# A change to a kernel

A Trainium2 kernel in raw Bass. Each change is traced through the code before it is run; then its result is given, and at the end why.

## The inputs

From the reference program:

~~~python
kernel_name = 'mk_adaln_d1_jaxref_r8_92ca05'
_drawn_inputs = setup_inputs
def setup_inputs(seed: int=0):
    np.random.seed(seed)
    _w = jnp.asarray
    def _L0_attn_setup():
        import jax, jax.numpy as jnp
        import numpy as np
        D_MODEL = 128
        NUM_HEADS = 16
        HEAD_DIM = D_MODEL // NUM_HEADS
        key = jax.random.key(seed)
        ks = jax.random.split(key, 5)
        B, S = (1, 512)
        scale = 0.02
        return {'x': jax.random.normal(ks[0], (B, S, D_MODEL), dtype=jnp.float32), 'w_q': jax.random.normal(ks[1], (D_MODEL, D_MODEL), dtype=jnp.float32) * scale, 'w_k': jax.random.normal(ks[2], (D_MODEL, D_MODEL), dtype=jnp.float32) * scale, 'w_v': jax.random.normal(ks[3], (D_MODEL, D_MODEL), dtype=jnp.float32) * scale, 'w_o': jax.random.normal(ks[4], (D_MODEL, D_MODEL), dtype=jnp.float32) * scale}
    _L0_attn_in = _L0_attn_setup()
    def _L0_ffn_setup():
        import jax, jax.numpy as jnp
        import numpy as np
        SL, BS, HS, FF, E, TOPK = (256, 2, 128, 512, 8, 2)
        key = jax.random.key(seed)
        ks = jax.random.split(key, 6)
        T = SL * BS
        x = jax.random.normal(ks[0], (SL, BS, HS), jnp.float32)
        scores = jax.random.uniform(ks[1], (T, E), jnp.float32)
        expert_weights = jax.random.uniform(ks[2], (T, TOPK), jnp.float32)
        expert_indices = jax.random.randint(ks[3], (T, TOPK), 0, E, jnp.int32)
        w1 = jax.random.normal(ks[4], (E, HS, FF), jnp.float32) * (1.0 / np.sqrt(HS))
        w2 = jax.random.normal(ks[5], (E, FF, HS), jnp.float32) * (1.0 / np.sqrt(FF))
        bias = jnp.zeros((HS,), jnp.float32)
        return dict(x=x, scores=scores, expert_weights=expert_weights, expert_indices=expert_indices, w1=w1, w2=w2, bias=bias)
    _L0_ffn_in = _L0_ffn_setup()
    _L0_c = _w((lambda *s: np.random.randn(*s).astype(np.float32) * 0.05)(2, 128))
    _L0_wmod = _w((lambda *s: np.random.randn(*s).astype(np.float32) * 0.05)(128, 6 * 128) * 128 ** (-0.5))
    _d = {'L0_attn_x': _L0_attn_in['x'], 'L0_attn_w_q': _L0_attn_in['w_q'], 'L0_attn_w_k': _L0_attn_in['w_k'], 'L0_attn_w_v': _L0_attn_in['w_v'], 'L0_attn_w_o': _L0_attn_in['w_o'], 'L0_ffn_scores': _L0_ffn_in['scores'], 'L0_ffn_expert_weights': _L0_ffn_in['expert_weights'], 'L0_ffn_expert_indices': _L0_ffn_in['expert_indices'], 'L0_ffn_w1': _L0_ffn_in['w1'], 'L0_ffn_w2': _L0_ffn_in['w2'], 'L0_ffn_bias': _L0_ffn_in['bias'], 'L0_c': _L0_c, 'L0_wmod': _L0_wmod}
    _x0 = _d['L0_attn_x']
    _d['L0_attn_x'] = jax.random.normal(jax.random.fold_in(jax.random.key(seed), 1), (2, 1024, 128), dtype=_x0.dtype)
    del _x0
    return _d
def setup_inputs(seed=0):
    import zlib
    import numpy as np
    out = dict(_drawn_inputs(seed))
    spreads = {'L0_ffn_bias': (0.0, 0.317)}
    factors = {'L0_attn_w_q': 8.0, 'L0_attn_w_k': 8.0, 'L0_attn_w_v': 8.0, 'L0_attn_w_o': 8.0}
    for name, (base, spread) in spreads.items():
        noise = np.random.default_rng([zlib.crc32(name.encode()), seed]).standard_normal(out[name].shape)
        drawn = base * np.exp(spread * noise) if base else spread * noise
        out[name] = jnp.asarray(drawn.astype(out[name].dtype))
    for name, factor in factors.items():
        out[name] = (out[name] * factor).astype(out[name].dtype)
    return out
~~~

## The kernel

This version passes the check below. Parts that the changes do not touch are left out, as marked.

~~~python
from contextlib import ExitStack
import concourse.bass as bass
from concourse import mybir
F32 = mybir.dt.float32
BF16 = mybir.dt.bfloat16
I32 = mybir.dt.int32
ALU = mybir.AluOpType
ACT = mybir.ActivationFunctionType
AX = mybir.AxisListType
P = 128
EPS = 1e-5
def adaln_block(nc, x, w_q, w_k, w_v, w_o, expert_weights, expert_indices, w1, w2, bias, c, wmod, out):
    B, S, D = x.shape
    H, HD = 16, 8
    assert D == P and H * HD == D
    T = B * S
    NT = T // P
    TB = S // P
    CH = 512
    NCH = T // CH
    CT = CH // P
    E, _, FF = w1.shape
    FT, TOPK = expert_indices.shape
    assert FT == CH
    FB = FF // P
    PARTS = 3
    TERMS = 6
    ROWS = TERMS * HD
    MROWS = 2
    HG = 64
    QH = 4
    G = B * H // QH
    HALVES = S // CH
    U = G * HALVES
    SLOTS = 4
    KT = S // P
    VC = HD + 1
    SCALE = float(HD) ** -0.5
    XB = KT * QH
    MT = QH * CT
    CHAIN = 11
    RSQRT_BITS = 0x5F3759DF
    WARM = 40
    PRING = 4
    ctx = ExitStack()
    with ctx:
        def sb(name, shape, dt=F32):
            return ctx.enter_context(nc.sbuf_tensor(name, shape, dt))
        def sem(name):
            return ctx.enter_context(nc.semaphore(name))
        q_rows = nc.dram_tensor("q_rows", [B * H, ROWS, S], BF16).ap()
        k_rows = nc.dram_tensor("k_rows", [B * H, ROWS, S], BF16).ap()
        gate_rows = nc.dram_tensor("gate_rows", [E, FT], F32).ap()
        x_sb = sb("x_sb", [P, NT, D])
        xn = sb("xn", [P, NT, D])
# ... lines 56 to 59 left out
        wo_t = sb("wo_t", [P, B, D])
# ... lines 61 to 63 left out
        mod = sb("mod", [P, 6, B])
# ... lines 65 to 70 left out
        ident = sb("ident", [P, P])
        ident_b = sb("ident_b", [P, P], BF16)
        ones = sb("ones", [P, P])
        bn = sb("bn", [P, NT, 6])
        mv = sb("mv", [P, NT, 2])
        ve = sb("ve", [P, NT])
        sd = sb("sd", [P, NT])
        rs = sb("rs", [P, 4, NT])
# ... lines 79 to 82 left out
        q_buf = [sb(f"q_buf{n}", [P, 2, CH], BF16) for n in range(SLOTS)]
        k_buf = [sb(f"k_buf{n}", [P, QH, S], BF16) for n in range(2)]
# ... lines 85 to 90 left out
        probs = sb("probs", [P, PRING, QH, CH])
        o_sb = sb("o_sb", [P, CH])
        o_rec = sb("o_rec", [P, CT, QH])
        heads = sb("heads", [P, B, HALVES, CT, D])
        heads_t = sb("heads_t", [P, NCH, CH])
# ... lines 96 to 102 left out
        h2_t = sb("h2_t", [P, FT])
        w1_sb = [sb(f"w1_sb{n}", [P, FF]) for n in range(2)]
        w2_sb = [sb(f"w2_sb{n}", [P, FB, D]) for n in range(2)]
        act = sb("act", [P, 2, FT])
        acg = sb("acg", [P, 2, FT])
        y_t = sb("y_t", [P, FT])
        res = x_sb
        ps = ctx.enter_context(nc.psum_tensor("ps", [P, 8, 512], F32))
        row_scores = [ps[:, 0:2, :], ps[:, 2:4, :]]
        col_scores = [ps[:, 4, :], ps[:, 5, :]]
        acc = ps[:, 6, :]
        misc = ps[:, 7, :]
        names = ["c_in", "c_turned", "wts_in", "wo_in", "wmod_in", "small_in", "ident_made", "fills_made", "k_filled", "q_cleared", "v_ones", "ones_made", "ident_cleared", "part_low2",
# ... lines 116 to 133 left out
        out_rows = out.rearrange("b (t p) d -> p (b t) d", p=P)
        q_write = q_rows.rearrange("(b h) (d t) n -> b (h d) t n", b=B, t=TERMS)
        k_write = k_rows.rearrange("(b h) (d t) n -> b (h d) t n", b=B, t=TERMS)
        PROJ = [(0, 1, 4), (0, 0, 5), (1, 1, 0), (1, 0, 6), (2, 1, 5), (3, 1, 4), (2, 0, 5), (3, 0, 4)]
        NP0 = 4
        V_BANK = [7, 4, 6, 6]
        T_BANK = [2, 3, 6, 6]
        PIECES = {-21: ("turn", 3), -20: ("proj", 5), -19: ("proj", 6), -17: ("proj", 7), -16: ("value", 2),
                  -15: ("value", 3), -14: ("gates", 0), -13: ("clear", 0)}
        STEPS = SLOTS * KT
        def stream(i, q, lead):
            n = q + lead
            unit = i * SLOTS + n // KT
            if n < 0 or (type(unit) is int and unit >= U):
                return None
            return unit, n // KT % SLOTS, n % KT
        def start_of(i, q, lead):
            found = stream(i, q, lead)
            return found if found is not None and found[2] == 0 else None
        def pipeline(eng, step):
            for q in range(-LEAD_ROW, 0):
                step(0, q)
            with eng.Fori(0, U // SLOTS - 1) as i:
                for q in range(STEPS):
                    step(i, q)
            for q in range(STEPS):
                step(U // SLOTS - 1, q)
# ... lines 161 to 171 left out
        def load_q(eng, buf, g, half, first=False):
# ... lines 173 to 177 left out
        def load_k(eng, buf, g):
            for par in range(2):
                src = k_rows.rearrange("(g r two) w n -> g two w r n", r=2, two=2)[g, par]
                eng.dma_start(k_buf[buf][HG * par:HG * par + ROWS, par::2, :], src).then_inc(k_in[buf], 16)
        def stage_values(eng, buf, g):
            eng.dma_start(v_st[:, buf, :, :, :], v_all[:, g, :, :, :]).then_inc(v_in[buf], 16)
        def send_max_rows(eng, v_next, buf, pair):
            eng.wait_ge(s["m_copied"], 2 * v_next - 1 + pair)
            for par in range(2):
                eng.dma_start(q_buf[buf][HG * par + ROWS:HG * par + ROWS + MROWS, pair, :],
                              mrow_sb[pair][MROWS * par:MROWS * par + MROWS, :]).then_inc(
                                  s["m_rows_b" if pair else "m_rows_a"], 16)
        @block.sync
        def _(sp):
# ... lines 192 to 202 left out
            for n in range(2):
                for par in range(2):
                    sp.dma_start(k_buf[n][HG * par + ROWS:HG * par + ROWS + MROWS, par::2, :], one_rows[:, :, :]).then_inc(s["k_filled"], 16)
            for n in range(NP0 - 1):
                spill(sp, n, [(s["part_high"], n + 1), (s["part_mid"], n + 1), (s["part_low"], n + 1)])
            sp.wait_ge(spilled[1], 48)
            sp.wait_ge(s["q_cleared"], SLOTS + 1)
            load_q(sp, 0, 0, 0, first=True)
            sp.wait_ge(spilled[0], 48)
# ... lines 212 to 218 left out
            load_q(sp, 3, 1, 1, first=True)
            sp.wait_ge(s["v_made"], NT // 2)
            stage_values(sp, 0, 0)
            stage_values(sp, 1, 1)
            def step(i, q):
                if start_of(i, q, LEAD_MA):
                    u, t, _ = stream(i, q, LEAD_MA)
                    send_max_rows(sp, u + 1, t, 0)
                if start_of(i, q, LEAD_MB):
                    u, t, _ = stream(i, q, LEAD_MB)
                    send_max_rows(sp, u + 1, t, 1)
                if type(i) is int and q == -12:
                    for n in range(4, 8):
                        spill(sp, n, [(s["part_low2"], n - 3), None, None])
                    sp.wait_ge(s["gate_t_sb"], 1)
                    sp.dma_start(gate_rows[:, :], gate_t[:, :]).then_inc(s["gate_spilled"], 16)
                if q == -1:
                    for n in range(4, 8):
                        sp.wait_ge(spilled[n], 48)
                    sp.wait_ge(s["gate_spilled"], 16)
                    sp.dma_start(gate_b[:, :, :], gate_rows.rearrange("(o e) t -> o e t", o=1).to_broadcast([P, E, FT])).then_inc(s["gate_b_in"], 16)
                load = start_of(i, q, LEAD_LOAD)
                if load and not (type(load[0]) is int and load[0] < SLOTS):
                    u, t, _ = load
                    g = i * 2 + (q + LEAD_LOAD) // KT // 2
                    sp.wait_ge(s["col_mm"], (u - 3) * XB)
                    load_q(sp, t, g, t % 2)
                    if t % 2 == 0:
                        sp.wait_ge(s["col_mm"], (u - 2) * XB)
                        load_k(sp, t // 2, g)
                load = start_of(i, q, LEAD_LOAD_V)
                if load and load[1] % 2 == 0 and not (type(load[0]) is int and load[0] < SLOTS):
                    u, t, _ = load
                    sp.wait_ge(s["value_mm"], PRING + KT * (u - 2))
                    stage_values(sp, t // 2, i * 2 + (q + LEAD_LOAD_V) // KT // 2)
            pipeline(sp, step)
            w1_v = w1.rearrange("e k f -> k e f")
            w2_v = w2.rearrange("e (b p) d -> p e b d", p=P)
            for n in range(2):
                sp.dma_start(w1_sb[n][:, :], w1_v[:, n, :]).then_inc(s[f"w1_in{n}"], 16)
                sp.dma_start(w2_sb[n][:, :, :], w2_v[:, n, :, :]).then_inc(s[f"w2_in{n}"], 16)
            for n in range(1, NCH):
                sp.wait_ge(s["x1_made"], (n + 1) * CT)
                sp.dma_start(out_rows[:, n * CT:(n + 1) * CT, :], res[:, n * CT:(n + 1) * CT, :]).then_inc(s["stored"], 16)
            with sp.Fori(0, E // 2 - 1) as i:
                for n in range(2):
                    sp.wait_ge(s["ff1_mm"], (i * 2 + n + 1) * FB)
                    sp.dma_start(w1_sb[n][:, :], w1_v[:, i * 2 + n + 2, :]).then_inc(s[f"w1_in{n}"], 16)
                    sp.wait_ge(s["ff2_mm"], (i * 2 + n + 1) * FB)
                    sp.dma_start(w2_sb[n][:, :, :], w2_v[:, i * 2 + n + 2, :, :]).then_inc(s[f"w2_in{n}"], 16)
            sp.wait_ge(s["y_added"], CT)
            sp.dma_start(out_rows[:, 0:CT, :], res[:, 0:CT, :]).then_inc(s["stored"], 16)
            sp.wait_ge(s["stored"], 16 * NCH)
        @block.gpsimd
        def _(pool):
            pool.memset(ident[:, :], 0.0).then_inc(s["ident_cleared"], 1)
            pool.wait_ge(s["ident_cleared"], 1)
            pool.affine_select(out=ident[:, :], in_=ident[:, :], compare_op=ALU.not_equal, fill=1.0, base=0,
# ... lines 277 to 302 left out
            def step(i, q):
                if start_of(i, q, LEAD_MA):
                    split_max(stream(i, q, LEAD_MA)[0] + 1, 0)
                if start_of(i, q, LEAD_MB):
                    split_max(stream(i, q, LEAD_MB)[0] + 1, 1)
                piece, n = PIECES.get(q, (None, 0))
                if piece == "proj":
                    low2(n)
                if q == -10:
                    pool.wait_ge(s["gbb_tok_made"], 1)
                    pool.wait_ge(s["xn_made"], NT)
                    for n in range(CT, NT):
                        pool.tensor_tensor(x_sb[:, n, :], x_sb[:, n, :], gbb_tok[:, n // TB, :], ALU.add).then_inc(s["x_biased"], 1)
            pipeline(pool, step)
        @block.scalar
        def _(ac):
# ... lines 319 to 330 left out
            def high(n):
                chunk, is_k, bank = PROJ[n]
                ac.wait_ge(s["qk_mm"], n + 1)
                ac.activation(split[:, chunk, is_k, 0, :], ps[:, bank, :], ACT.Copy).then_inc(s["part_high"], 1)
# ... lines 335 to 359 left out
            def copy_max(pair, v_next):
                ac.wait_ge(s["m_turned"], 2 * v_next - 1 + pair)
                ac.activation(mrow_sb[pair][:, :], misc_b[0:2 * MROWS, :], ACT.Copy).then_inc(s["m_copied"], 1)
            def copy_acc(u_next):
                ac.wait_ge(s["value_mm"], PRING + KT * u_next)
                ac.activation(o_sb[:, :], acc, ACT.Copy).then_inc(s["acc_copied"], 1)
            misc_b = misc.bitcast(BF16)[:, 0:CH]
            def step(i, q):
                now = stream(i, q, LEAD_COL)
                for j in range(QH):
                    if now:
                        u, _, kt = now
                        if j == 0:
                            ac.wait_ge(s["value_mm"], KT * u + kt + 1)
                        ac.wait_ge(s["col_mm"], XB * u + kt * QH + j + 1)
                        ac.activation(probs[:, kt % PRING, j, :], col_scores[j % 2], ACT.Exp,
                                      scale=SCALE).then_inc(s["exp_done"], 1)
                    if j == 2 and start_of(i, q, LEAD_ACC):
                        copy_acc(stream(i, q, LEAD_ACC)[0] + 1)
                if start_of(i, q, LEAD_MA):
                    copy_max(0, stream(i, q, LEAD_MA)[0] + 1)
                if start_of(i, q, LEAD_MB):
                    copy_max(1, stream(i, q, LEAD_MB)[0] + 1)
                piece, n = PIECES.get(q, (None, 0))
                if piece == "turn":
                    modulate(n)
                if piece == "proj":
                    high(n)
                    mid(n)
                if piece == "value":
                    values(n)
                if piece == "gates":
                    ac.wait_ge(s["gates_turned"], 1)
                    ac.activation(gbb_tok[:, :, :], ps[:, 6, 0:B * D].rearrange("p (b d) -> p b d", b=B), ACT.Copy).then_inc(s["gbb_tok_made"], 1)
                    ac.activation(wo_t[:, :, :], ps[:, 6, B * D:2 * B * D].rearrange("p (b d) -> p b d", b=B), ACT.Copy).then_inc(s["wo_turned_sb"], 1)
                    ac.activation(o_rec[:, 0, 1:2], ident[:, 0:1], ACT.Copy).then_inc(s["exp_done"], 2)
            pipeline(ac, step)
            for n in range(NCH):
                ac.wait_ge(s["hd_turned"], n + 1)
                ac.activation(heads_t[:, n, :], ps[:, 4 + n % 2, :], ACT.Copy).then_inc(s["hd_sb"], 1)
            ac.wait_ge(s["xn2_turned"], 1)
            ac.activation(h2_t[:, :], ps[:, 6, :], ACT.Identity, bias=mod[:, 3, 0:1], scale=mod[:, 4, 0:1]).then_inc(s["h2_made"], 1)
            def gelus(i):
                for n in range(2 * FB):
                    g = i * 2 * FB + n
                    ac.wait_ge(s["ff1_mm"], g + 1)
                    ac.wait_ge(s["gated"], g + 1)
                    ac.activation(act[:, n % 2, :], ps[:, n % 2, :], ACT.Gelu).then_inc(s["gelu_done"], 1)
            with ac.Fori(0, E // 2) as i:
                gelus(i)
            ac.wait_ge(s["ff2_mm"], E * FB)
            ac.activation(y_t[:, :], ps[:, 2, :], ACT.Identity, bias=gbb[:, 0:1], scale=mod[:, 5, 0:1]).then_inc(s["y_sb"], 1)
        @block.vector
        def _(ve_):
            v = ve_
            def rstd_chain(a, b, var_sem, count, done, base):
                v.wait_ge(var_sem, count)
                y, half_bits = rs[:, 3, a:b], rs[:, 2, a:b].bitcast(I32)
                v.tensor_scalar(half_bits, ve[:, a:b].bitcast(I32), 1, None, ALU.logical_shift_right).then_inc(done, 1)
                v.wait_ge(done, base + 1)
                v.tensor_scalar(y.bitcast(I32), half_bits, -1, RSQRT_BITS, ALU.mult, ALU.add).then_inc(done, 1)
                for n in range(3):
                    v.wait_ge(done, base + 2 + 3 * n)
                    v.tensor_tensor(rs[:, 0, a:b], y, ve[:, a:b], ALU.mult).then_inc(done, 1)
                    v.wait_ge(done, base + 3 + 3 * n)
                    v.scalar_tensor_tensor(out=rs[:, 1, a:b], in0=rs[:, 0, a:b], scalar=-0.5, in1=y,
                                           op0=ALU.mult, op1=ALU.mult).then_inc(done, 1)
                    v.wait_ge(done, base + 4 + 3 * n)
                    v.scalar_tensor_tensor(out=y, in0=rs[:, 1, a:b], scalar=1.5, in1=y,
                                           op0=ALU.add, op1=ALU.mult).then_inc(done, 1)
                v.wait_ge(done, base + CHAIN)
# ... lines 431 to 442 left out
            def deviation(b):
                rstd_chain(b * TB, (b + 1) * TB, s["var_ready"], b + 1, s["rstd"], CHAIN * b)
            def normalised(b):
                for t in range(TB):
                    n = b * TB + t
                    v.tensor_scalar(xn[:, n, :], x_sb[:, n, :], mv[:, n, 0:1], rs[:, 3, n:n + 1],
                                    ALU.subtract, ALU.mult).then_inc(s["xn_made"], 1)
# ... lines 450 to 465 left out
            def modulation(n, a, b, one):
                v.wait_ge(s["mod_mm"], n + 1)
                v.tensor_copy(mod[:, a:b, :], ps[:, 1, a * B:b * B].rearrange("p (n b) -> p n b", b=B)).then_inc(s["mod_made"], 1)
                v.wait_ge(s["mod_made"], 2 * n + 1)
                v.tensor_scalar(mod[:, one, :], mod[:, one, :], 1.0, None, ALU.add).then_inc(s["mod_made"], 1)
            modulation(0, 0, 2, 1)
            statistics(1)
            def low(n):
                chunk, is_k, _ = PROJ[n]
                v.wait_ge(s["part_mid"], n + 1)
                v.tensor_tensor(split[:, chunk, is_k, 2, :], resid[:, n % 4, :], split[:, chunk, is_k, 1, :],
                                ALU.subtract).then_inc(s["part_low"], 1)
            residual(0)
            for n in range(NP0):
# ... lines 480 to 482 left out
            deviation(1)
            normalised(1)
            modulation(1, 2, 6, 4)
            v.memset(o_rec[:, 0, 0:1], 0.0).then_inc(s["max_done"], 2)
            v.tensor_scalar(sgn[:, :, :], mod[:, 2:6:3, :], 0.0, 2.0, ALU.is_ge, ALU.mult).then_inc(s["gates_made"], 1)
            v.scalar_tensor_tensor(out=mag[:, :, :], in0=mod[:, 2:6:3, :], scalar=-1.0, in1=mod[:, 2:6:3, :],
                                   op0=ALU.mult, op1=ALU.max).then_inc(s["gates_made"], 1)
            v.wait_ge(s["gates_made"], 2)
            v.tensor_scalar(mag[:, :, :], mag[:, :, :], 0.25, None, ALU.max).then_inc(s["gates_made"], 1)
            v.wait_ge(s["gates_made"], 3)
            v.scalar_tensor_tensor(out=mod[:, 2:6:3, :], in0=sgn[:, :, :], scalar=-1.0, in1=mag[:, :, :],
                                   op0=ALU.add, op1=ALU.mult).then_inc(s["gates_made"], 1)
            v.wait_ge(s["gates_made"], 4)
            v.wait_ge(s["wo_in"], 16)
            v.wait_ge(s["mod_made"], 4)
            for b in range(B):
                v.tensor_scalar(wo_g[:, b, :], w_nat[:, 3, :], mod[:, 2, b:b + 1], None, ALU.mult).then_inc(s["wo_made"], 1)
            v.wait_ge(s["small_in"], 48)
            v.tensor_scalar(gbb[:, :], mod[:, 5, :], bias_sb[:, 0:1], None, ALU.mult).then_inc(s["gbb_made"], 1)
            v.wait_ge(s["gbb_made"], 1)
            v.wait_ge(s["ones_made"], 1)
# ... lines 504 to 507 left out
            for e in range(E):
                v.scalar_tensor_tensor(out=hit[:, e, :, :], in0=idx_f[:, :, :], scalar=float(e), in1=ew[:, :, :],
                                       op0=ALU.is_equal, op1=ALU.mult).then_inc(s["gate_made"], 1)
            v.wait_ge(s["gate_made"], 1 + E)
            v.tensor_reduce(gate[:, :, :].rearrange("p t e -> p e t"), hit[:, :, :, :], AX.X, ALU.add).then_inc(s["gate_made"], 1)
            residual(NP0)
            def row_max(v_next, m):
                v.wait_ge(s["row_mm"], MT * (v_next - 1) + m + 1)
                j, t = m // CT, m % CT
                v.tensor_reduce(negmax[:, j // 2, t, j % 2:j % 2 + 1], row_scores[m % 2].rearrange("p a k -> p (a k)"),
                                AX.X, ALU.max, negate=True).then_inc(s["max_done"], 1)
            def normalise(u_next, b, quad, half):
                o = misc.rearrange("p (t j w) -> p t j w", t=CT, j=QH)
                v.wait_ge(s["o_turned"], u_next)
                v.reciprocal(o_rec[:, :, :], o[:, :, :, HD]).then_inc(s["o_rec_made"], 1)
                v.wait_ge(s["o_rec_made"], u_next)
                v.tensor_tensor(heads[:, b, half, :, bass.ds(quad * QH * HD, QH * HD)].rearrange("p t (j d) -> p t j d", j=QH), o[:, :, :, 0:HD],
                                o_rec[:, :, :].rearrange("p t (j o) -> p t j o", o=1).to_broadcast([P, CT, QH, HD]),
                                ALU.mult).then_inc(s["o_made"], 1)
            def step(i, q):
                now = stream(i, q, LEAD_ROW)
                piece, n = PIECES.get(q - 1, (None, 0))
                if piece == "proj":
                    residual(n)
                if piece == "gates":
                    v.wait_ge(s["gate_turned"], 1)
                    v.tensor_copy(gate_t[:, :], ps[0:E, 4, :]).then_inc(s["gate_t_sb"], 1)
                if piece == "clear":
                    v.wait_ge(s["wo_turned_sb"], 1)
                    v.memset(acc, 0.0).then_inc(s["value_mm"], PRING)
                if now:
                    for m in range(2 * now[2], 2 * now[2] + 2):
                        row_max(now[0] + 1, m)
                if start_of(i, q, 0):
                    u, t, _ = stream(i, q, 0)
                    normalise(u + 1, i // 2, i % 2 * 2 + t // 2, t % 2)
            pipeline(v, step)
            for n in range(NCH):
                v.wait_ge(s["proj_mm"], n + 1)
                if n == 1:
                    v.wait_ge(s["x_biased"], NT - CT)
                for t in range(CT):
                    v.tensor_tensor(res[:, n * CT + t, :], ps[:, n % 2, t * P:(t + 1) * P], x_sb[:, n * CT + t, :],
                                    ALU.add).then_inc(s["x1_made"], 1)
                if n == 0:
                    for t in range(CT):
                        v.wait_ge(s["x1_made"], t + 1)
                        v.bn_stats(bn[:, t, :], res[:, t, :]).then_inc(s["st2"], 1)
                    for t in range(CT):
                        v.wait_ge(s["st2"], t + 1)
                        v.bn_aggr(mv[:, t, :], bn[:, t, :]).then_inc(s["st2"], 1)
                    v.wait_ge(s["st2"], 2 * CT)
                    v.tensor_scalar(ve[:, 0:CT], mv[:, 0:CT, 1], EPS, None, ALU.add).then_inc(s["var2"], 1)
                    rstd_chain(0, CT, s["var2"], 1, s["rstd2"], 0)
                    for t in range(CT):
                        v.tensor_scalar(xn[:, t, :], res[:, t, :], mv[:, t, 0:1], rs[:, 3, t:t + 1],
                                        ALU.subtract, ALU.mult).then_inc(s["xn2"], 1)
            v.wait_ge(s["gate_b_in"], 16)
            v.tensor_copy(o_rec[:, 0, 0:1], ones[:, 0:1]).then_inc(s["gated"], 2)
            def gates(i):
                for n in range(2 * FB):
                    g = i * 2 * FB + n
                    v.wait_ge(s["gelu_done"], g + 1)
                    v.tensor_tensor(acg[:, n % 2, :], act[:, n % 2, :], gate_b[:, i * 2 + n // FB, :], ALU.mult).then_inc(s["gated"], 1)
            with v.Fori(0, E // 2) as i:
                gates(i)
            v.wait_ge(s["y_turned"], 1)
            for t in range(CT):
                v.tensor_tensor(res[:, t, :], ps[:, 3, t * P:(t + 1) * P], res[:, t, :], ALU.add).then_inc(s["y_added"], 1)
        @block.tensor
        def _(pe):
# ... lines 579 to 581 left out
            pe.wait_ge(s["c_in"], 16)
            pe.transpose(ps[:, 0, 384:384 + B], c_sb[:, :], ident[0:B, 0:B]).then_inc(s["c_turned"], 1)
            pe.wait_ge(s["wts_in"], 48)
            for n in range(3):
# ... lines 586 to 589 left out
            def modulation(a, b):
                for n in range(a, b):
                    mm = pe.matmul(ps[:, 1, n * B:(n + 1) * B], wmod_sb[:, n * D:(n + 1) * D], c_t[:, 3, :], start=True, stop=True)
                mm.then_inc(s["mod_mm"], 1)
# ... lines 594 to 623 left out
            def row_tile(i, q, m):
                u, buf, _ = stream(i, q, LEAD_ROW)
                j, t = m // CT, m % CT
                if m == 0:
                    loads = i + (q + LEAD_ROW) // STEPS + 1
                    pe.wait_ge(q_in[buf], 64 * loads - 32)
                    if q == -LEAD_ROW:
                        pe.wait_ge(s["k_filled"], 64)
                    if buf % 2 == 0:
                        pe.wait_ge(k_in[buf // 2], 32 * loads)
                pe.wait_ge(s["max_done"], MT * u + m + 1)
                for a in range(S // 512):
                    mm = pe.matmul(row_scores[m % 2][:, a, :], q_buf[buf][:, j // 2, t * P:(t + 1) * P],
                                   k_buf[buf // 2][:, j, a * 512:(a + 1) * 512], start=True, stop=True)
                mm.then_inc(s["row_mm"], 1)
            def col_tile(i, q, j):
                u, buf, kt = stream(i, q, LEAD_COL)
                if kt == 0 and j == 0:
                    pe.wait_ge(s["m_rows_a"], 32 * (u + 1))
                if kt == 0 and j == 2:
                    pe.wait_ge(s["m_rows_b"], 32 * (u + 1))
                pe.wait_ge(s["exp_done"], XB * u + kt * QH + j + 1)
                pe.matmul(col_scores[j % 2], k_buf[buf // 2][:, j, kt * P:(kt + 1) * P], q_buf[buf][:, j // 2, :],
                          start=True, stop=True).then_inc(s["col_mm"], 1)
            def turn_max(v_next, pair):
                pe.wait_ge(s["max_split"], 4 * v_next - 2 + 2 * pair)
                for t in range(CT):
                    mm = pe.transpose(misc_b[0:2 * MROWS, t * P:(t + 1) * P],
                                      mparts[:, pair, t, :, :].rearrange("p j w -> p (j w)"), ident_b[:, :])
                mm.then_inc(s["m_turned"], 1)
            def turn_out(u_next):
                pe.wait_ge(s["acc_copied"], u_next)
                for t in range(CT):
                    mm = pe.transpose(misc[:, t * P:(t + 1) * P], o_sb[:, t * P:(t + 1) * P], ident[:, :])
                mm.then_inc(s["o_turned"], 1)
            def value_tile(i, q):
                u, t, kt = stream(i, q, LEAD_VALUE)
                pe.wait_ge(s["exp_done"], 2 + XB * u + QH * (kt + 1))
                if kt == 0:
                    if t % 2 == 0:
                        pe.wait_ge(v_in[t // 2], 16 * (i + (q + LEAD_VALUE) // STEPS + 1))
                    if type(u) is not int or u > 0:
                        pe.wait_ge(s["acc_copied"], u)
                for j in range(QH):
                    mm = pe.matmul(acc[32 * j:32 * j + VC, :], v_st[:, t // 2, kt, j, :], probs[:, kt % PRING, j, :],
                                   start=(kt == 0), stop=(kt == KT - 1))
                mm.then_inc(s["value_mm"], 1)
            def step(i, q):
                col, row, value = stream(i, q, LEAD_COL), stream(i, q, LEAD_ROW), stream(i, q, LEAD_VALUE)
                if col:
                    col_tile(i, q, 0)
                    col_tile(i, q, 1)
                if value:
                    value_tile(i, q)
                if col:
                    col_tile(i, q, 2)
                    col_tile(i, q, 3)
                if row:
                    row_tile(i, q, 2 * row[2])
                if start_of(i, q, 0):
                    u = stream(i, q, 0)[0]
                    pe.wait_ge(s["m_copied"], 2 * u + 5 if type(u) is not int else min(2 * u + 5, 2 * U))
                    if type(u) is int and u > U - 2:
                        pe.wait_ge(s["o_made"], u)
                    turn_out(u + 1)
                if row:
                    row_tile(i, q, 2 * row[2] + 1)
                if start_of(i, q, LEAD_MA):
                    u = stream(i, q, LEAD_MA)[0]
                    if type(u) is not int or u > 0:
                        pe.wait_ge(s["m_copied"], 2 * u)
                    turn_max(u + 1, 0)
                if start_of(i, q, LEAD_MB):
                    u = stream(i, q, LEAD_MB)[0]
                    pe.wait_ge(s["m_copied"], 2 * u + 1)
                    if type(u) is not int or u > 1:
                        pe.wait_ge(s["o_made"], u - 1)
                    turn_max(u + 1, 1)
                piece, n = PIECES.get(q, (None, 0))
                if piece == "turn":
                    turn_xn(n)
                if piece == "proj":
                    if n == 5:
                        pe.wait_ge(s["v_made"], 2 * CT)
                    else:
                        pe.wait_ge(s["resid_made"], n - 1)
                    project(n)
                if piece == "value":
                    pe.wait_ge(s["v_made"], n * CT)
                    project_v(n)
                if piece == "gates":
                    pe.wait_ge(s["gbb_made"], 1 + B)
                    pe.wait_ge(s["v_made"], NT)
                    for b in range(B):
                        pe.matmul(ps[:, 6, b * D:(b + 1) * D], gbb_w[:, b, :], ident[:, :], start=True, stop=True)
                    pe.wait_ge(s["wo_made"], B)
                    for b in range(B):
                        mm = pe.transpose(ps[:, 6, (B + b) * D:(B + b + 1) * D], wo_g[:, b, :], ident[:, :])
                    mm.then_inc(s["gates_turned"], 1)
                    pe.wait_ge(s["gate_made"], 2 + E)
                    pe.wait_ge(s["resid_made"], 8)
                    for t in range(CT):
                        mm = pe.transpose(ps[0:E, 4, t * P:(t + 1) * P], gate[:, t, :], ident[:, :])
                    mm.then_inc(s["gate_turned"], 1)
                if PIECES.get(q - 1, (None, 0))[0] == "clear":
                    pe.wait_ge(s["value_mm"], PRING)
                    pe.wait_ge(s["gate_t_sb"], 1)
            pipeline(pe, step)
            def turn_heads(n):
                b, half = n // HALVES, n % HALVES
                if n >= 2:
                    pe.wait_ge(s["hd_sb"], n - 1)
                for t in range(CT):
                    mm = pe.transpose(ps[:, 4 + n % 2, t * P:(t + 1) * P], heads[:, b, half, t, :],
                                      ident[:, :])
                mm.then_inc(s["hd_turned"], 1)
            pe.wait_ge(s["o_made"], U)
            turn_heads(0)
            for n in range(NCH):
                if n + 1 < NCH:
                    turn_heads(n + 1)
                pe.wait_ge(s["hd_sb"], n + 1)
                if n >= 2:
                    pe.wait_ge(s["x1_made"], (n - 1) * CT)
                for t in range(CT):
                    mm = pe.matmul(ps[:, n % 2, t * P:(t + 1) * P], heads_t[:, n, t * P:(t + 1) * P], wo_t[:, n // HALVES, :],
                                   start=True, stop=True)
                mm.then_inc(s["proj_mm"], 1)
            for t in range(CT):
                pe.wait_ge(s["xn2"], t + 1)
                mm = pe.transpose(ps[:, 6, t * P:(t + 1) * P], xn[:, t, :], ident[:, :])
            mm.then_inc(s["xn2_turned"], 1)
            pe.wait_ge(s["h2_made"], 1)
            pe.wait_ge(s["x1_made"], NT)
            def ff1(i, n, count):
                if n % FB == 0:
                    pe.wait_ge(s[f"w1_in{n // FB}"], 16 * (i + 1))
                pe.matmul(ps[:, n % 2, :], w1_sb[n // FB][:, (n % FB) * P:(n % FB + 1) * P], h2_t[:, :],
                          start=True, stop=True).then_inc(s["ff1_mm"], 1)
            def ff2(i, n, start, stop):
                if n % FB == 0:
                    pe.wait_ge(s[f"w2_in{n // FB}"], 16 * (i + 1))
                pe.wait_ge(s["gated"], i * 2 * FB + n + 3)
                pe.matmul(ps[:, 2, :], w2_sb[n // FB][:, n % FB, :], acg[:, n % 2, :], start=start, stop=stop,
                          skip_group_check=True).then_inc(s["ff2_mm"], 1)
            def experts(i, first, last):
                for n in range(2 * FB):
                    if not (last and n == 2 * FB - 1):
                        if n + 1 < 2 * FB:
                            ff1(i, n + 1, None)
                        else:
                            ff1(i + 1, 0, None)
                    ff2(i, n, first and n == 0, last and n == 2 * FB - 1)
            ff1(0, 0, None)
            experts(0, True, False)
            with pe.Fori(1, E // 2 - 1) as i:
                experts(i, False, False)
            experts(E // 2 - 1, False, True)
            pe.wait_ge(s["y_sb"], 1)
            for t in range(CT):
                mm = pe.transpose(ps[:, 3, t * P:(t + 1) * P], y_t[:, t * P:(t + 1) * P], ident[:, :])
            mm.then_inc(s["y_turned"], 1)
LEAD_ACC = 2
LEAD_VALUE = 9
LEAD_COL = LEAD_VALUE + 2
LEAD_MB = LEAD_COL + 3
LEAD_MA = LEAD_MB + 3
LEAD_ROW = LEAD_MB + 8
LEAD_LOAD_V = 24
LEAD_LOAD = 27
_INS = ["L0_attn_x", "L0_attn_w_q", "L0_attn_w_k", "L0_attn_w_v", "L0_attn_w_o", "L0_ffn_expert_weights",
        "L0_ffn_expert_indices", "L0_ffn_w1", "L0_ffn_w2", "L0_ffn_bias", "L0_c", "L0_wmod"]
def kernel(**inputs):
# ... lines 797 to 802 left out
    for name in _INS:
        a = _np.ascontiguousarray(inputs[name])
        arrays[f"in_{name}_dram"] = a
        args.append(nc.dram_tensor(f"in_{name}_dram", a.shape, _mybir.dt.from_np(a.dtype), kind="ExternalInput").ap())
    out = nc.dram_tensor("out_dram", inputs["L0_attn_x"].shape, _mybir.dt.float32, kind="ExternalOutput").ap()
# ... lines 808 to 811 left out
~~~

## The check

Each version is built for the chip and then run in the instruction-level simulator with its race detector on. The run must end, and the outputs must be finite and agree with the reference within bounds. A version can fail by a data race, a semaphore race, a deadlock, NaN or inf, wrong values, a read of memory that it has not written, or a refusal by the build. The simulator fills memory that was never written with NaN and refuses most reads of bytes that still belong to an earlier tile.

## Change 1, to the kernel above

~~~diff
--- before.py
+++ after.py
@@ -106,10 +106,10 @@
         act = sb("act", [P, 2, FT])
         acg = sb("acg", [P, 2, FT])
         y_t = sb("y_t", [P, FT])
+        credit = sb("credit", [P, 3])
         res = x_sb
         ps = ctx.enter_context(nc.psum_tensor("ps", [P, 8, 512], F32))
         row_scores = [ps[:, 0:2, :], ps[:, 2:4, :]]
-        col_scores = [ps[:, 4, :], ps[:, 5, :]]
         acc = ps[:, 6, :]
         misc = ps[:, 7, :]
         names = ["c_in", "c_turned", "wts_in", "wo_in", "wmod_in", "small_in", "ident_made", "fills_made", "k_filled", "q_cleared", "v_ones", "ones_made", "ident_cleared", "part_low2",
@@ -134,13 +134,22 @@
         out_rows = out.rearrange("b (t p) d -> p (b t) d", p=P)
         q_write = q_rows.rearrange("(b h) (d t) n -> b (h d) t n", b=B, t=TERMS)
         k_write = k_rows.rearrange("(b h) (d t) n -> b (h d) t n", b=B, t=TERMS)
+        STEPS = SLOTS * KT
         PROJ = [(0, 1, 4), (0, 0, 5), (1, 1, 0), (1, 0, 6), (2, 1, 5), (3, 1, 4), (2, 0, 5), (3, 0, 4)]
         NP0 = 4
         V_BANK = [7, 4, 6, 6]
         T_BANK = [2, 3, 6, 6]
         PIECES = {-21: ("turn", 3), -20: ("proj", 5), -19: ("proj", 6), -17: ("proj", 7), -16: ("value", 2),
                   -15: ("value", 3), -14: ("gates", 0), -13: ("clear", 0)}
-        STEPS = SLOTS * KT
+        TAIL = STEPS - LEAD_ROW + 1
+        TAIL_PIECES = {TAIL: ("turn", 0), TAIL + 1: ("proj", 0), TAIL + 3: ("turn", 1), TAIL + 4: ("proj", 1),
+                       TAIL + 5: ("norm", 0), TAIL + 7: ("turn", 2), TAIL + 8: ("proj", 2)}
+        def col_bank(i, q, j):
+            return (4, 5, 0, 1)[j] if in_tail(i, q) else 4 + j % 2
+        def in_tail(i, q):
+            return type(i) is int and i > 0 and q >= TAIL
+        def tail_piece(i, q):
+            return TAIL_PIECES.get(q, (None, 0)) if in_tail(i, q) else (None, 0)
         def stream(i, q, lead):
             n = q + lead
             unit = i * SLOTS + n // KT
@@ -220,7 +229,13 @@
             sp.wait_ge(s["v_made"], NT // 2)
             stage_values(sp, 0, 0)
             stage_values(sp, 1, 1)
+            w1_v = w1.rearrange("e k f -> k e f")
+            w2_v = w2.rearrange("e (b p) d -> p e b d", p=P)
             def step(i, q):
+                if type(i) is int and i > 0 and q == TAIL:
+                    for n in range(2):
+                        sp.dma_start(w1_sb[n][:, :], w1_v[:, n, :]).then_inc(s[f"w1_in{n}"], 16)
+                        sp.dma_start(w2_sb[n][:, :, :], w2_v[:, n, :, :]).then_inc(s[f"w2_in{n}"], 16)
                 if start_of(i, q, LEAD_MA):
                     u, t, _ = stream(i, q, LEAD_MA)
                     send_max_rows(sp, u + 1, t, 0)
@@ -252,11 +267,6 @@
                     sp.wait_ge(s["value_mm"], PRING + KT * (u - 2))
                     stage_values(sp, t // 2, i * 2 + (q + LEAD_LOAD_V) // KT // 2)
             pipeline(sp, step)
-            w1_v = w1.rearrange("e k f -> k e f")
-            w2_v = w2.rearrange("e (b p) d -> p e b d", p=P)
-            for n in range(2):
-                sp.dma_start(w1_sb[n][:, :], w1_v[:, n, :]).then_inc(s[f"w1_in{n}"], 16)
-                sp.dma_start(w2_sb[n][:, :, :], w2_v[:, n, :, :]).then_inc(s[f"w2_in{n}"], 16)
             for n in range(1, NCH):
                 sp.wait_ge(s["x1_made"], (n + 1) * CT)
                 sp.dma_start(out_rows[:, n * CT:(n + 1) * CT, :], res[:, n * CT:(n + 1) * CT, :]).then_inc(s["stored"], 16)
@@ -363,6 +373,9 @@
             def copy_acc(u_next):
                 ac.wait_ge(s["value_mm"], PRING + KT * u_next)
                 ac.activation(o_sb[:, :], acc, ACT.Copy).then_inc(s["acc_copied"], 1)
+            def copy_heads(n):
+                ac.wait_ge(s["hd_turned"], n + 1)
+                ac.activation(heads_t[:, n, :], ps[:, 2, :], ACT.Copy).then_inc(s["hd_sb"], 1)
             misc_b = misc.bitcast(BF16)[:, 0:CH]
             def step(i, q):
                 now = stream(i, q, LEAD_COL)
@@ -372,7 +385,7 @@
                         if j == 0:
                             ac.wait_ge(s["value_mm"], KT * u + kt + 1)
                         ac.wait_ge(s["col_mm"], XB * u + kt * QH + j + 1)
-                        ac.activation(probs[:, kt % PRING, j, :], col_scores[j % 2], ACT.Exp,
+                        ac.activation(probs[:, kt % PRING, j, :], ps[:, col_bank(i, q, j), :], ACT.Exp,
                                       scale=SCALE).then_inc(s["exp_done"], 1)
                     if j == 2 and start_of(i, q, LEAD_ACC):
                         copy_acc(stream(i, q, LEAD_ACC)[0] + 1)
@@ -392,21 +405,26 @@
                     ac.wait_ge(s["gates_turned"], 1)
                     ac.activation(gbb_tok[:, :, :], ps[:, 6, 0:B * D].rearrange("p (b d) -> p b d", b=B), ACT.Copy).then_inc(s["gbb_tok_made"], 1)
                     ac.activation(wo_t[:, :, :], ps[:, 6, B * D:2 * B * D].rearrange("p (b d) -> p b d", b=B), ACT.Copy).then_inc(s["wo_turned_sb"], 1)
-                    ac.activation(o_rec[:, 0, 1:2], ident[:, 0:1], ACT.Copy).then_inc(s["exp_done"], 2)
+                    ac.activation(credit[:, 1:2], ident[:, 0:1], ACT.Copy).then_inc(s["exp_done"], 2)
+                piece, n = tail_piece(i, q)
+                if piece == "turn":
+                    copy_heads(n)
+                if piece == "norm":
+                    ac.wait_ge(s["xn2_turned"], 1)
+                    ac.activation(h2_t[:, :], ps[:, 2, :], ACT.Identity, bias=mod[:, 3, 0:1], scale=mod[:, 4, 0:1]).then_inc(s["h2_made"], 1)
             pipeline(ac, step)
-            for n in range(NCH):
-                ac.wait_ge(s["hd_turned"], n + 1)
-                ac.activation(heads_t[:, n, :], ps[:, 4 + n % 2, :], ACT.Copy).then_inc(s["hd_sb"], 1)
-            ac.wait_ge(s["xn2_turned"], 1)
-            ac.activation(h2_t[:, :], ps[:, 6, :], ACT.Identity, bias=mod[:, 3, 0:1], scale=mod[:, 4, 0:1]).then_inc(s["h2_made"], 1)
-            def gelus(i):
+            def gelu(i, n):
+                g = i * 2 * FB + n
+                ac.wait_ge(s["ff1_mm"], g + 1)
+                ac.wait_ge(s["gated"], g + 1)
+                ac.activation(act[:, n % 2, :], ps[:, n % 2, :], ACT.Gelu).then_inc(s["gelu_done"], 1)
+            gelu(0, 0)
+            copy_heads(NCH - 1)
+            for n in range(1, 2 * FB):
+                gelu(0, n)
+            with ac.Fori(1, E // 2) as i:
                 for n in range(2 * FB):
-                    g = i * 2 * FB + n
-                    ac.wait_ge(s["ff1_mm"], g + 1)
-                    ac.wait_ge(s["gated"], g + 1)
-                    ac.activation(act[:, n % 2, :], ps[:, n % 2, :], ACT.Gelu).then_inc(s["gelu_done"], 1)
-            with ac.Fori(0, E // 2) as i:
-                gelus(i)
+                    gelu(i, n)
             ac.wait_ge(s["ff2_mm"], E * FB)
             ac.activation(y_t[:, :], ps[:, 2, :], ACT.Identity, bias=gbb[:, 0:1], scale=mod[:, 5, 0:1]).then_inc(s["y_sb"], 1)
         @block.vector
@@ -483,7 +501,7 @@
             deviation(1)
             normalised(1)
             modulation(1, 2, 6, 4)
-            v.memset(o_rec[:, 0, 0:1], 0.0).then_inc(s["max_done"], 2)
+            v.memset(credit[:, 0:1], 0.0).then_inc(s["max_done"], 2)
             v.tensor_scalar(sgn[:, :, :], mod[:, 2:6:3, :], 0.0, 2.0, ALU.is_ge, ALU.mult).then_inc(s["gates_made"], 1)
             v.scalar_tensor_tensor(out=mag[:, :, :], in0=mod[:, 2:6:3, :], scalar=-1.0, in1=mod[:, 2:6:3, :],
                                    op0=ALU.mult, op1=ALU.max).then_inc(s["gates_made"], 1)
@@ -524,6 +542,26 @@
                 v.tensor_tensor(heads[:, b, half, :, bass.ds(quad * QH * HD, QH * HD)].rearrange("p t (j d) -> p t j d", j=QH), o[:, :, :, 0:HD],
                                 o_rec[:, :, :].rearrange("p t (j o) -> p t j o", o=1).to_broadcast([P, CT, QH, HD]),
                                 ALU.mult).then_inc(s["o_made"], 1)
+            def add_projection(n):
+                v.wait_ge(s["proj_mm"], n + 1)
+                if n == 1:
+                    v.wait_ge(s["x_biased"], NT - CT)
+                for t in range(CT):
+                    v.tensor_tensor(res[:, n * CT + t, :], ps[:, 3, t * P:(t + 1) * P], x_sb[:, n * CT + t, :],
+                                    ALU.add).then_inc(s["x1_made"], 1)
+            def second_norm():
+                for t in range(CT):
+                    v.wait_ge(s["x1_made"], t + 1)
+                    v.bn_stats(bn[:, t, :], res[:, t, :]).then_inc(s["st2"], 1)
+                for t in range(CT):
+                    v.wait_ge(s["st2"], t + 1)
+                    v.bn_aggr(mv[:, t, :], bn[:, t, :]).then_inc(s["st2"], 1)
+                v.wait_ge(s["st2"], 2 * CT)
+                v.tensor_scalar(ve[:, 0:CT], mv[:, 0:CT, 1], EPS, None, ALU.add).then_inc(s["var2"], 1)
+                rstd_chain(0, CT, s["var2"], 1, s["rstd2"], 0)
+                for t in range(CT):
+                    v.tensor_scalar(xn[:, t, :], res[:, t, :], mv[:, t, 0:1], rs[:, 3, t:t + 1],
+                                    ALU.subtract, ALU.mult).then_inc(s["xn2"], 1)
             def step(i, q):
                 now = stream(i, q, LEAD_ROW)
                 piece, n = PIECES.get(q - 1, (None, 0))
@@ -541,29 +579,16 @@
                 if start_of(i, q, 0):
                     u, t, _ = stream(i, q, 0)
                     normalise(u + 1, i // 2, i % 2 * 2 + t // 2, t % 2)
+                piece, n = tail_piece(i, q)
+                if piece == "proj":
+                    add_projection(n)
+                if piece == "proj" and n == 0:
+                    second_norm()
+                if piece == "proj" and n == NCH - 2:
+                    v.wait_ge(s["gate_b_in"], 16)
+                    v.tensor_copy(credit[:, 2:3], ones[:, 0:1]).then_inc(s["gated"], 2)
             pipeline(v, step)
-            for n in range(NCH):
-                v.wait_ge(s["proj_mm"], n + 1)
-                if n == 1:
-                    v.wait_ge(s["x_biased"], NT - CT)
-                for t in range(CT):
-                    v.tensor_tensor(res[:, n * CT + t, :], ps[:, n % 2, t * P:(t + 1) * P], x_sb[:, n * CT + t, :],
-                                    ALU.add).then_inc(s["x1_made"], 1)
-                if n == 0:
-                    for t in range(CT):
-                        v.wait_ge(s["x1_made"], t + 1)
-                        v.bn_stats(bn[:, t, :], res[:, t, :]).then_inc(s["st2"], 1)
-                    for t in range(CT):
-                        v.wait_ge(s["st2"], t + 1)
-                        v.bn_aggr(mv[:, t, :], bn[:, t, :]).then_inc(s["st2"], 1)
-                    v.wait_ge(s["st2"], 2 * CT)
-                    v.tensor_scalar(ve[:, 0:CT], mv[:, 0:CT, 1], EPS, None, ALU.add).then_inc(s["var2"], 1)
-                    rstd_chain(0, CT, s["var2"], 1, s["rstd2"], 0)
-                    for t in range(CT):
-                        v.tensor_scalar(xn[:, t, :], res[:, t, :], mv[:, t, 0:1], rs[:, 3, t:t + 1],
-                                        ALU.subtract, ALU.mult).then_inc(s["xn2"], 1)
-            v.wait_ge(s["gate_b_in"], 16)
-            v.tensor_copy(o_rec[:, 0, 0:1], ones[:, 0:1]).then_inc(s["gated"], 2)
+            add_projection(NCH - 1)
             def gates(i):
                 for n in range(2 * FB):
                     g = i * 2 * FB + n
@@ -642,8 +667,10 @@
                     pe.wait_ge(s["m_rows_a"], 32 * (u + 1))
                 if kt == 0 and j == 2:
                     pe.wait_ge(s["m_rows_b"], 32 * (u + 1))
-                pe.wait_ge(s["exp_done"], XB * u + kt * QH + j + 1)
-                pe.matmul(col_scores[j % 2], k_buf[buf // 2][:, j, kt * P:(kt + 1) * P], q_buf[buf][:, j // 2, :],
+                if in_tail(i, q) and j == 2:
+                    pe.wait_ge(s["max_done"], 2 + MT * U)
+                pe.wait_ge(s["exp_done"], XB * u + kt * QH + j + (-1 if in_tail(i, q - 1) else 1))
+                pe.matmul(ps[:, col_bank(i, q, j), :], k_buf[buf // 2][:, j, kt * P:(kt + 1) * P], q_buf[buf][:, j // 2, :],
                           start=True, stop=True).then_inc(s["col_mm"], 1)
             def turn_max(v_next, pair):
                 pe.wait_ge(s["max_split"], 4 * v_next - 2 + 2 * pair)
@@ -668,6 +695,23 @@
                     mm = pe.matmul(acc[32 * j:32 * j + VC, :], v_st[:, t // 2, kt, j, :], probs[:, kt % PRING, j, :],
                                    start=(kt == 0), stop=(kt == KT - 1))
                 mm.then_inc(s["value_mm"], 1)
+            def turn_heads(n):
+                b, half = n // HALVES, n % HALVES
+                if n > 0:
+                    pe.wait_ge(s["hd_sb"], n)
+                if n == 2:
+                    pe.wait_ge(s["h2_made"], 1)
+                for t in range(CT):
+                    mm = pe.transpose(ps[:, 2, t * P:(t + 1) * P], heads[:, b, half, t, :], ident[:, :])
+                mm.then_inc(s["hd_turned"], 1)
+            def project_heads(n):
+                pe.wait_ge(s["hd_sb"], n + 1)
+                if n > 0:
+                    pe.wait_ge(s["x1_made"], n * CT)
+                for t in range(CT):
+                    mm = pe.matmul(ps[:, 3, t * P:(t + 1) * P], heads_t[:, n, t * P:(t + 1) * P], wo_t[:, n // HALVES, :],
+                                   start=True, stop=True)
+                mm.then_inc(s["proj_mm"], 1)
             def step(i, q):
                 col, row, value = stream(i, q, LEAD_COL), stream(i, q, LEAD_ROW), stream(i, q, LEAD_VALUE)
                 if col:
@@ -725,36 +769,23 @@
                     for t in range(CT):
                         mm = pe.transpose(ps[0:E, 4, t * P:(t + 1) * P], gate[:, t, :], ident[:, :])
                     mm.then_inc(s["gate_turned"], 1)
+                piece, n = tail_piece(i, q)
+                if piece == "turn":
+                    pe.wait_ge(s["max_done"], 2 + MT * U)
+                    pe.wait_ge(s["o_made"], min(U, (U // 2) * (n // HALVES + 1)) - (1 if n == NCH - 2 else 0))
+                    turn_heads(n)
+                if piece == "proj":
+                    project_heads(n)
+                if piece == "norm":
+                    pe.wait_ge(s["hd_sb"], 2)
+                    for t in range(CT):
+                        pe.wait_ge(s["xn2"], t + 1)
+                        mm = pe.transpose(ps[:, 2, t * P:(t + 1) * P], xn[:, t, :], ident[:, :])
+                    mm.then_inc(s["xn2_turned"], 1)
                 if PIECES.get(q - 1, (None, 0))[0] == "clear":
                     pe.wait_ge(s["value_mm"], PRING)
                     pe.wait_ge(s["gate_t_sb"], 1)
             pipeline(pe, step)
-            def turn_heads(n):
-                b, half = n // HALVES, n % HALVES
-                if n >= 2:
-                    pe.wait_ge(s["hd_sb"], n - 1)
-                for t in range(CT):
-                    mm = pe.transpose(ps[:, 4 + n % 2, t * P:(t + 1) * P], heads[:, b, half, t, :],
-                                      ident[:, :])
-                mm.then_inc(s["hd_turned"], 1)
-            pe.wait_ge(s["o_made"], U)
-            turn_heads(0)
-            for n in range(NCH):
-                if n + 1 < NCH:
-                    turn_heads(n + 1)
-                pe.wait_ge(s["hd_sb"], n + 1)
-                if n >= 2:
-                    pe.wait_ge(s["x1_made"], (n - 1) * CT)
-                for t in range(CT):
-                    mm = pe.matmul(ps[:, n % 2, t * P:(t + 1) * P], heads_t[:, n, t * P:(t + 1) * P], wo_t[:, n // HALVES, :],
-                                   start=True, stop=True)
-                mm.then_inc(s["proj_mm"], 1)
-            for t in range(CT):
-                pe.wait_ge(s["xn2"], t + 1)
-                mm = pe.transpose(ps[:, 6, t * P:(t + 1) * P], xn[:, t, :], ident[:, :])
-            mm.then_inc(s["xn2_turned"], 1)
-            pe.wait_ge(s["h2_made"], 1)
-            pe.wait_ge(s["x1_made"], NT)
             def ff1(i, n, count):
                 if n % FB == 0:
                     pe.wait_ge(s[f"w1_in{n // FB}"], 16 * (i + 1))
@@ -774,12 +805,17 @@
                         else:
                             ff1(i + 1, 0, None)
                     ff2(i, n, first and n == 0, last and n == 2 * FB - 1)
+            pe.wait_ge(s["exp_done"], 2 + XB * U)
             ff1(0, 0, None)
+            pe.wait_ge(s["o_made"], U)
+            turn_heads(NCH - 1)
+            project_heads(NCH - 1)
             experts(0, True, False)
             with pe.Fori(1, E // 2 - 1) as i:
                 experts(i, False, False)
             experts(E // 2 - 1, False, True)
             pe.wait_ge(s["y_sb"], 1)
+            pe.wait_ge(s["x1_made"], NT)
             for t in range(CT):
                 mm = pe.transpose(ps[:, 3, t * P:(t + 1) * P], y_t[:, t * P:(t + 1) * P], ident[:, :])
             mm.then_inc(s["y_turned"], 1)
~~~

### Trace

1. The diff, hunk by hunk.
- A `credit` tile [P,3] is added and `col_scores` is dropped.
- `STEPS` moves up. `TAIL`, `TAIL_PIECES`, `col_bank`, `in_tail` and `tail_piece` are new. Column scores take banks 4, 5, 0, 1 in the tail.
- SP: the first loads of `w1_sb` and `w2_sb` move into the step `q == TAIL` (`w1_in*`, `w2_in*`).
- ACT: `copy_heads` reads bank 2, Exp reads `col_bank`, the `exp_done` credit moves to `credit[:,1:2]`, h2 is made in the tail from bank 2, and gelu 0 is peeled around `copy_heads(3)`.
- DVE: the `max_done` and `gated` credits move to `credit`. `add_projection` (bank 3) and `second_norm` enter the tail.
- PE: new waits in `col_tile`; `turn_heads` (bank 2) and `project_heads` (bank 3) enter the tail. The last chunk sits after `ff1(0,0)`, and an `x1_made` wait is added before the y transposes.

2. Constants: NT=16, CT=4, NCH=4, U=16, KT=8, STEPS=32, XB=32, MT=16, LEAD_COL=11, LEAD_MB=14, LEAD_MA=17, LEAD_ROW=22, TAIL=11. Tail pieces: 11 turn 0, 12 proj 0, 14 turn 1, 15 proj 1, 16 norm, 18 turn 2, 19 proj 2. `in_tail` needs an int `i > 0`. The prologue has i=0 and the Fori variable is not an int, since the passing code already tests `type(u) is not int`. So only i=3, q≥11 is tail. No negative key of `PIECES` meets it.

3. Are banks 0 to 3 free at q=11? Rows need q+22<32, so the last row tile is at q=9. `pe.wait_ge(s["max_done"], 2 + MT * U)` asks for 258, which is the credit of 2 plus 256 row maxima. It stands before column j=2 (bank 0) and again before `turn_heads(0)` (bank 2). DVE reaches it at its q=9, before any tail wait. The banks are free.

4. Does the looser `exp_done` wait overwrite an unread bank? Let T be the tile index; after k Exps the value is 2+k. At q=11, `in_tail(i, 10)` is false, so the wait is T+1, meaning Exps through T-2 are done. Tile j=0 in bank 4 follows j=2 of q=10, which is T-2; j=1 in bank 5 likewise. From q=12 the wait is T-1, meaning Exps through T-4 are done, and T-4 is the last user of that bank. The last column step is q=20. ACT picks the bank with the same `i, q, j`. No overwrite.

5. Does the probs ring still hold? ACT at q=11 has u=14, kt=6 and waits `value_mm` 119, which less the credit of 4 is 115 value tiles, through index 114. PE issues that at q=9. Value index 117 at q=12 needs 472 Exps, the columns through q=10. Neither wait looks ahead of its producer.

6. Bank 2 in sequence. Heads 0 is copied by ACT at q=11 (`hd_sb` 1). Heads 1 at q=14 waits `hd_sb` 1. The norm at q=16 waits `hd_sb` 2. Heads 2 at q=18 waits `hd_sb` 2 and `h2_made` 1. Heads 3 waits `hd_sb` 3. The first ff2 follows `project_heads(3)`, which waited `hd_sb` 4. Every new writer waits for the last ACT read.

7. Bank 3 in sequence. `project_heads(n)` for n>0 waits `x1_made` n*4: 4, 8, 12, each the end of the previous DVE read. The y transposes wait `x1_made` 16. Each matmul in bank 3 is a single start/stop group, so clearing the bank's written bits costs nothing. The ff2 accumulation in bank 2 starts after the last transpose there, with no other write to that bank until it ends.

8. Are the heads complete when turned? `normalise` writes b=0 for units 0 to 7, so `o_made` 8 covers n=0 and 1. For n=2 the value is min(16,16)-1=15; unit 14 is the last with half 0, and unit 15 writes half 1 only. n=3 waits `o_made` 16. The offset of one is justified.

9. Can the engines block one another? DVE at q=12 waits `proj_mm` 1; PE reaches it after `hd_sb` 1, from ACT q=11. PE q=15 needs `x1_made` 4 from DVE q=12. PE q=16 runs `turn_out(15)` first, whose `acc_copied` 15 comes from ACT q=14 at `value_mm` 124, the PE value tile of q=14. The norm then needs `xn2` 4 from DVE q=12. ACT at q=16 finishes its Exps, then waits `xn2_turned`. PE q=18 needs `o_made` 15 from DVE q=16, whose `o_turned` 15 preceded the norm. PE q=19 needs `x1_made` 8 from DVE q=15. DVE q=24 needs `turn_out(16)`, which needs ACT's copy at q=22. All edges point backwards.

10. The hand-over to the experts. PE waits `exp_done` 514, all Exps, before `ff1(0,0)` writes bank 0; `h2_made` was waited for at q=18. ACT runs `gelu(0,0)` with `gated` at its credit 2, then `copy_heads(3)`. PE meanwhile issues heads 3 and waits `hd_sb` 4. ACT's order matches: `ff1_mm` 1 comes before `hd_turned` 4 on PE. ff2 0 waits `gated` 3, which DVE gives after `add_projection(3)`, already fed by `proj_mm` 4. No cycle.

11. Gelu trips: Python n=0..7 for i=0, then Fori 1 to 3, ending at g=31. `ff1_mm` and `ff2_mm` end at 32, matching E*FB. Gate g writes `acg[n%2]` after gelu g, hence after `ff1(g)`, which PE issued after `ff2(g-2)`. The Trainium skill's TensorE page says matmuls start and end in program order, so that buffer is free.

12. SP. The weight tiles have separate names and their loads count 16 each, as before. The reloads wait for `ff1_mm` and `ff2_mm`. The stores need `x1_made` up to 16, which DVE reaches without anything that SP issues after them. The loads of max rows are over by q=10.

13. New operands and first reads. `credit` columns are written only, by DVE, ACT and DVE, at disjoint bytes; 12 bytes a partition is small. Keeping the `gated` credit off `o_rec` matters, since DVE issues it at q=19 before the normalise of q=24. `heads_t`, `wo_t` and `xn` are read after `hd_sb` or `xn2`. The two `scalar` operands of h2 come from DVE through `xn2` and `xn2_turned`. DVE and ACT reads of PSUM are legal. Same-engine dependent reads in `second_norm` keep their `x1_made`, `st2` and `rstd2` waits.

14. Did `second_norm` lose an ordering by moving? It overwrites `xn`, `bn`, `mv`, `rs` and `ve` of the first four tiles, whose earlier readers fed the projections that precede the row scores. `proj_mm` comes after those on PE. The bodies of `turn_xn` and `statistics` are left out; nothing printed reads these tiles late. `x_biased` is still waited for at n=1.

15. Weighing: no fault found. The riskiest new access is the four-bank column reuse of banks 0 and 1, closed by the `max_done` 258 wait on entry and `exp_done` 514 on exit. Any remaining risk lies in lines left out. The forecast is a pass.

Verdict before the run: it passes the check (chance of passing: 86 in 100).

### Result

The version passed the check.

## Why change 1 passed

A near version failed with a data race:

~~~text
RaceCondition: Single-core race (core 0)
WRITE(o_rec) without proper synchronization with prior op WRITE(o_rec) which is DVE instruction #436, but this WRITE is only synchronized with DVE instructions through #431.
Prior Instruction I-2460 : DVE TensorCopy out=[dt.float32@o_rec_set:[[16, 128], [1, 1]]] in=[dt.float32@ones_set:[[128, 128], [1, 1]]]  update:S[gated]+=2
Current Instruction I-2462 : DVE Reciprocal wait:S[o_turned]>=16 out=[dt.float32@o_rec_set:[[16, 128], [1, 16]]] in=[dt.float32@ps_set+3592:[[4096, 128], [32, 16]]]  update:S[o_rec_made]++1
~~~

From that version to this one:

~~~diff
--- before.py
+++ after.py
@@ -107,8 +107,8 @@
         acg = sb("acg", [P, 2, FT])
         y_t = sb("y_t", [P, FT])
+        credit = sb("credit", [P, 3])
         res = x_sb
         ps = ctx.enter_context(nc.psum_tensor("ps", [P, 8, 512], F32))
         row_scores = [ps[:, 0:2, :], ps[:, 2:4, :]]
-        col_scores = [ps[:, 4, :], ps[:, 5, :]]
         acc = ps[:, 6, :]
         misc = ps[:, 7, :]
@@ -406,5 +406,5 @@
                     ac.activation(gbb_tok[:, :, :], ps[:, 6, 0:B * D].rearrange("p (b d) -> p b d", b=B), ACT.Copy).then_inc(s["gbb_tok_made"], 1)
                     ac.activation(wo_t[:, :, :], ps[:, 6, B * D:2 * B * D].rearrange("p (b d) -> p b d", b=B), ACT.Copy).then_inc(s["wo_turned_sb"], 1)
-                    ac.activation(o_rec[:, 0, 1:2], ident[:, 0:1], ACT.Copy).then_inc(s["exp_done"], 2)
+                    ac.activation(credit[:, 1:2], ident[:, 0:1], ACT.Copy).then_inc(s["exp_done"], 2)
                 piece, n = tail_piece(i, q)
                 if piece == "turn":
@@ -502,5 +502,5 @@
             normalised(1)
             modulation(1, 2, 6, 4)
-            v.memset(o_rec[:, 0, 0:1], 0.0).then_inc(s["max_done"], 2)
+            v.memset(credit[:, 0:1], 0.0).then_inc(s["max_done"], 2)
             v.tensor_scalar(sgn[:, :, :], mod[:, 2:6:3, :], 0.0, 2.0, ALU.is_ge, ALU.mult).then_inc(s["gates_made"], 1)
             v.scalar_tensor_tensor(out=mag[:, :, :], in0=mod[:, 2:6:3, :], scalar=-1.0, in1=mod[:, 2:6:3, :],
@@ -587,5 +587,5 @@
                 if piece == "proj" and n == NCH - 2:
                     v.wait_ge(s["gate_b_in"], 16)
-                    v.tensor_copy(o_rec[:, 0, 0:1], ones[:, 0:1]).then_inc(s["gated"], 2)
+                    v.tensor_copy(credit[:, 2:3], ones[:, 0:1]).then_inc(s["gated"], 2)
             pipeline(v, step)
             add_projection(NCH - 1)
~~~

The tail pulls the `gated` credit into the pipeline. On DVE it is issued at q=19, between `add_projection(2)` and the `normalise(16)` of q=24. What keeps it right is `v.tensor_copy(credit[:, 2:3], ones[:, 0:1])`: no other instruction touches those bytes.

The near version wrote `o_rec[:, 0, 0:1]` there. The message names that TensorCopy and the Reciprocal waiting `o_turned` 16. The rule is the message's: overlapping writes on DVE still need a semaphore path or an explicit drain between them. That Reciprocal's path runs through PE's `turn_out(16)`, whose `pe.wait_ge(s["o_made"], u)` asks for 15. DVE then issues four additions and the copy; if #431 is the `o_made` 15 product, the copy is #436, which fits the message (likely). Nothing before the Reciprocal waits on the credit's `gated` increment.

In the original kernel the same copy came after `pipeline`. It stood behind `proj_mm`, whose producer followed `pe.wait_ge(s["o_made"], U)`, so every `o_rec` access was already ordered before it.

The Trainium skill says the DVE DRAIN does not make a same-engine read-after-write safe; for two writes it does not say.

On a chip. No chip run of this version is shown, and a pass in the simulator leaves that open.

The trace in hindsight. The forecast was right. Step 13 decided it: it places the credit at q=19, before "the normalise of q=24", and notes that leaving `o_rec` matters, though without the missing `gated` wait that makes it a race. Recounted: `max_done` 258, `exp_done` 514, `value_mm` 119 and 124, `o_made` 15 for chunk 2, all as the trace has them. The pass settles, for the simulator, the bank reuse of steps 3, 4, 6 and 7 and the cycle search of step 9. Step 14 rested partly on the left-out `turn_xn` and `statistics`.

To carry over. When a dummy write that only raises a semaphore is moved earlier on its engine, check that its target bytes are not written again later without a wait that covers the dummy, or an explicit drain, in between; on DVE, queue order did not satisfy the race detector here.
